# A change to a kernel

A Trainium2 kernel in raw Bass. Each change is traced through the code before it is run; then its result is given, and at the end why.

## The inputs

From the reference program:

~~~python
kernel_name = 'mk_xattn_ffn_d4_seqx_r4_221e99'
~~~

The reference program's inputs, by name, type and shape:

~~~text
x: float32 [16, 256, 256]
ctx_1024: float32 [16, 256, 256]
L0_xattn_w_q: float32 [256, 256]
L0_xattn_w_k: float32 [256, 256]
L0_xattn_w_v: float32 [256, 256]
L0_xattn_w_o: float32 [256, 256]
L0_xattn_b_q: float32 [256]
L0_xattn_b_k: float32 [256]
L0_xattn_b_v: float32 [256]
L0_xattn_b_o: float32 [256]
L0_ffn_w_gate: float32 [1024, 256]
L0_ffn_w_up: float32 [1024, 256]
L0_ffn_w_down: float32 [256, 1024]
L1_xattn_igate_kernel: float32 [768, 4]
L1_xattn_igate_bias: float32 [4]
L1_xattn_fgate_kernel: float32 [768, 4]
L1_xattn_fgate_bias: float32 [4]
L1_xattn_outnorm_scale: float32 [256]
L1_ffn_W: float32 [256, 256]
L1_ffn_Wp: float32 [64, 256]
L1_ffn_bp: float32 [64]
L1_ffn_sim: float32 [64, 4]
L1_ffn_temp: float32 [1]
L1_ffn_Wd0: float32 [1, 256]
L1_ffn_Wu0: float32 [256, 1]
L1_ffn_Wd1: float32 [2, 256]
L1_ffn_Wu1: float32 [256, 2]
L1_ffn_Wd2: float32 [4, 256]
L1_ffn_Wu2: float32 [256, 4]
L1_ffn_Wd3: float32 [8, 256]
L1_ffn_Wu3: float32 [256, 8]
L2_xattn_ln_gamma: float32 [256]
L2_xattn_ln_beta: float32 [256]
L2_xattn_w_q: float32 [256, 1024]
L2_xattn_w_kv: float32 [256, 2048]
L2_xattn_w_out: float32 [1024, 256]
L2_xattn_b_out: float32 [256]
L2_xattn_gate: float32 [1]
L2_ffn_clip_x: float32 [1]
L2_ffn_clip_down: float32 [1]
L2_ffn_w_gate: float32 [704, 256]
L2_ffn_w_up: float32 [704, 256]
L2_ffn_w_down: float32 [256, 704]
L3_xattn_Wq: float32 [256, 256]
L3_xattn_Wk: float32 [256, 256]
L3_xattn_Wv: float32 [256, 256]
L3_xattn_Wo: float32 [256, 256]
L3_ffn_W1: float32 [8, 256, 1024]
L3_ffn_b1: float32 [8, 1024]
L3_ffn_W2: float32 [8, 1024, 256]
L3_ffn_b2: float32 [8, 256]
L3_ffn_Wg: float32 [256, 8]
L3_ffn_bg: float32 [8]
~~~

## The kernel

This version passes the check below. Parts that the changes do not touch are left out, as marked.

~~~python
import itertools
from contextlib import ExitStack
import numpy as np
import concourse.bass as bass
from concourse import mybir
P = 128
B = 16
S = 256
D = 256
TB = S // P
NT = B * TB
KC = D // P
# ... lines 13 to 23 left out
class Core:
    def __init__(self, nc, ctx, dram):
        self.nc, self.dram = nc, dram
        self.X = ctx.enter_context(nc.sbuf_tensor("X", [P, NT, D], F32))
        self.stats = ctx.enter_context(nc.sbuf_tensor("stats", [P, NT, 6], F32))
        self.mean = ctx.enter_context(nc.sbuf_tensor("mean", [P, NT], F32))
        self.rstd = ctx.enter_context(nc.sbuf_tensor("rstd", [P, NT], F32))
# ... lines 31 to 107 stand in the diff
        @block.sync
        def _(sp):
            first = 0
            for i in range(1, len(ended) + 1):
                if i == len(ended) or ended[i] != ended[i - 1] + 1:
                    sp.sem_clear(range(ended[first], ended[i - 1] + 1))
                    first = i
def wide_attention(core, tag, w_q, w_k, w_v, w_o, scale, b_o, gamma, beta, gate):
    nc, X, dram = core.nc, core.X, core.dram
    DH = 64
# ... lines 118 to 134 left out
    with ExitStack() as ctx:
        def sb(name, shape, dt=F32):
            return ctx.enter_context(nc.sbuf_tensor(f"{tag}_{name}", shape, dt))
        def ps(name, shape=(P, 512)):
            return ctx.enter_context(nc.psum_tensor(f"{tag}_{name}", list(shape), F32))
        def sem(name):
            return ctx.enter_context(nc.semaphore(f"{tag}_{name}"))
# ... lines 142 to 165 left out
        small_in = sem("small_in")
        ctx_in = [sem(f"ctx_in{i}") for i in range(2)]
        setup, gate_ready, xn_ready = sem("setup"), sem("gate_ready"), sem("xn_ready")
        full, free = ([sem(f"{n}{i}") for i in range(2)] for n in ("full", "free"))
# ... lines 170 to 175 left out
        N_SMALL = 16 * 5
        def filled(eng, name, b):
# ... lines 178 to 183 stand in the diff
            def load_weights(w, src, done):
                sp.dma_start(w[:, :, :], dram[src].rearrange("(c p) n -> p c n", p=P)).then_inc(done, 16)
            def column(dst, name):
                sp.dma_start(dst, dram[name].rearrange("(c p) -> p c", p=P),
                             allow_slow_non_contiguous=True).then_inc(small_in, 16)
            def load_ctx(b):
                if b >= 2:
                    bank, n = place["v11", b - 2]
                    sp.wait_ge(full[bank], n + 1)
# ... lines 193 to 203 left out
            load_weights(wo, w_o, wo_in)
# ... lines 205 to 207 left out
        def _(pool):
            for n in range(NPAIR * B):
                pool.wait_ge(p_ready, 2 * (n + 1))
                if n >= 2:
                    pool.wait_ge(pv_done, n - 1)
                nc.gpsimd.tensor_tensor(halves_sum[n % 2][:, :, :], probs[n % 2][:, :, 0, :], probs[n % 2][:, :, 1, :],
# ... lines 214 to 219 stand in the diff
            def exp(b, h):
# ... lines 221 to 224 left out
                nc.scalar.activation(probs[i // 2 % 2][:, i % 2, :, :], pT[i % 2][:, :], ACT.Exp, scale=scale).then_inc(p_ready, 1)
            def take_xnT(b):
                src, taken = filled(act, "xnT", b)
                for c in range(KC):
                    ins = nc.scalar.activation(xnT[:, c, :], src[:, c * S:(c + 1) * S], ACT.Identity, bias=bet[:, c:c + 1],
                                               scale=gam[:, c:c + 1])
# ... lines 231 to 247 left out
            for r in range(-2, B + 1):
                for p in range(NPAIR):
# ... lines 250 to 260 left out
                    if 0 <= r < B:
                        exp(r, 2 * p)
# ... lines 263 to 268 stand in the diff
            nc.vector.tensor_copy(sel[:, :, :], sel32[:, :].unsqueeze(2).to_broadcast([P, H, P])).then_inc(setup, 1)
            dve.wait_ge(gate_ready, 1)
            def normalize(b):
                if b:
                    bank, n = place["xnT", b - 1]
                    dve.wait_ge(full[bank], n + 1)
                for j in range(TB):
                    t = TB * b + j
                    nc.vector.tensor_scalar(xn[:, j, :], X[:, t, :], core.mean[:, t:t + 1], core.rstd[:, t:t + 1],
                                            ALU.subtract, ALU.mult).then_inc(xn_ready, 1)
# ... lines 279 to 464 left out
def mlstm(core):
    nc, X, dram = core.nc, core.X, core.dram
# ... lines 467 to 473 left out
    with ExitStack() as ctx:
        def sb(name, shape, dt=F32):
            return ctx.enter_context(nc.sbuf_tensor(f"L1x_{name}", shape, dt))
        def ps(name):
            return ctx.enter_context(nc.psum_tensor(f"L1x_{name}", [P, 512], F32))
        def sem(name):
            return ctx.enter_context(nc.semaphore(f"L1x_{name}"))
# ... lines 481 to 504 left out
        norm, inv, var, lnv, r, tmp, gain = (sb(s, [P, TB * NH]) for s in ("norm", "inv", "var", "lnv", "r", "tmp", "gain"))
# ... lines 506 to 511 left out
        small_in, gates_set, mask_set = sem("small_in"), sem("gates_set"), sem("mask_set")
# ... lines 513 to 524 left out
        hy_ready, hz_ready, x_new = sem("hy_ready"), sem("hz_ready"), sem("x_new")
# ... lines 526 to 531 stand in the diff
                def load_ctx(q):
                    part = slice(q * per, (q + 1) * per)
                    sp.dma_start(ctxT[:, part, :, :].rearrange("p b c s -> p (b c) s"),
                                 dram["ctxT"][part].rearrange("b (c p) s -> p (b c) s", p=P)).then_inc(ctx_in[q], 16)
                sp.dma_start(gk[:, :, :], dram["L1x_gates"].rearrange("(c p) n -> p c n", p=P)).then_inc(small_in, 16)
                load_ctx(0)
                sp.dma_start(centre[:, :], dram["L1x_centre"]).then_inc(small_in, 16)
                for i, name in enumerate(("L1x_fb", "L1x_ib")):
                    sp.dma_start(bias[:, i:i + 1], dram[name].rearrange("(p o) -> p o", o=1),
                                 allow_slow_non_contiguous=True).then_inc(small_in, 16)
# ... lines 542 to 546 left out
            def _(pool):
                for b in range(B):
                    pool.wait_ge(hy_ready, b + 1)
                    if b:
                        pool.wait_ge(x_new, b)
                    nc.gpsimd.tensor_tensor(hz[:, :, :], hy[b % 2][:, :, :].rearrange("p (j h) d -> p j (h d)", j=TB),
                                            scale_row[:, :].unsqueeze(1).to_broadcast([P, TB, D]), ALU.mult)\
                      .then_inc(hz_ready, 1)
                    pool.wait_ge(hz_ready, b + 1)
                    x_b = X[:, TB * b:TB * (b + 1), :]
                    nc.gpsimd.tensor_tensor(x_b, hz[:, :, :], x_b, ALU.add).then_inc(x_new, 1)
# ... lines 558 to 563 stand in the diff
                      .then_inc(xnT_ready, 1)
# ... lines 565 to 567 left out
                nc.scalar.activation(f_tmp[:, :], f_tmp[:, :], ACT.Exp, scale=-1.0).then_inc(f_exp_ready, 1)
                act.wait_ge(f_exp_ready, 1)
                nc.scalar.activation(f_tmp[:, :], f_tmp[:, :], ACT.Ln, bias=1.0).then_inc(f_log_ready, 1)
                act.wait_ge(fm_ready, 1)
                nc.scalar.activation(FM[:, :], FM[:, :], ACT.Exp, scale=-1.0, bias=neg_ib[:, :]).then_inc(E_ready, 1)
# ... lines 573 to 618 left out
            def _(dve):
                def normalize(b):
                    if b >= 2:
                        dve.wait_ge(xT_full, b - 1)
                    for j in range(TB):
                        t = TB * b + j
                        ins = nc.vector.tensor_scalar(xn[b % 2][:, j, :], X[:, t, :], core.mean[:, t:t + 1],
                                                      core.rstd[:, t:t + 1], ALU.subtract, ALU.mult)
                    ins.then_inc(xn_ready, 1)
                def take_v(b):
# ... lines 629 to 634 stand in the diff
                nc.vector.memset(v[:, :, :, :, DH:W1], 1.0).then_inc(cleared, 1)
                dve.wait_ge(small_in, 16 * 6)
                dve.wait_ge(cleared, 1)
                for part in range(2):
                    cols = slice(32 * part, 32 * part + NH)
                    at = gwin[:, :, LEAD + ROWS * part:LEAD + ROWS * part + NH]
# ... lines 641 to 849 left out
def routed_experts(core):
    nc, X, dram = core.nc, core.X, core.dram
# ... lines 852 to 860 left out
    with ExitStack() as ctx:
        def sb(name, shape, dt=F32):
            return ctx.enter_context(nc.sbuf_tensor(f"L3f_{name}", shape, dt))
        def sem(name):
            return ctx.enter_context(nc.semaphore(f"L3f_{name}"))
# ... lines 866 to 882 left out
        first = ExitStack()
        with first:
            def sb1(name, shape, dt=F32):
                return first.enter_context(nc.sbuf_tensor(f"L3f_{name}", shape, dt))
            def sem1(name):
                return first.enter_context(nc.semaphore(f"L3f_{name}"))
            def ps1(name):
                return first.enter_context(nc.psum_tensor(f"L3f_{name}", [P, 512], F32))
# ... lines 891 to 906 left out
            step, d_ready, e_ready, g_ready, chosen_ready, counted, slots_ready, ones_ready, pads_ready = (sem1(s) for s in (
                "step", "d_ready", "e_ready", "g_ready", "chosen_ready", "counted", "slots_ready", "ones_ready",
# ... lines 909 to 914 stand in the diff
                    sp.dma_start(Wg[:, :, :], dram["L3f_Wg"].rearrange("(c p) n -> p c n", p=P)).then_inc(c_in, 16)
                    sp.dma_start(bg[:, :], dram["L3f_bg"].partition_broadcast(P)).then_inc(c_in, 16)
                    sp.dma_start(prefer[:, :], dram["L3f_prefer"].partition_broadcast(P)).then_inc(c_in, 16)
                    sp.dma_start(tri[:, :], dram["L3f_tri"]).then_inc(c_in, 16)
                    sp.dma_start(ids[:, :], dram["L3f_ids"]).then_inc(c_in, 16)
                    sp.dma_start(region_start[:, :], dram["L3f_regions"].partition_broadcast(P)).then_inc(c_in, 16)
                    sp.dma_start(b1[:, :, :], dram["L3f_b1"].rearrange("e (c p) -> p e c", p=P),
                                 allow_slow_non_contiguous=True).then_inc(b1_in, 16)
                    load_expert(sp, 0)
                    load_expert(sp, 1)
                    sp.dma_start(dram["out"].rearrange("b (j p) d -> p (b j) d", p=P), X[:, :, :]).then_inc(out_in, 16)
                @block.scalar
                def _(act):
                    def over_experts(i):
                        ts = slice(TB * first_of[i], TB * (first_of[i] + GROUPS[i]))
                        act.wait_ge(d_ready, 2 * i + 1)
                        nc.scalar.activation(p8[:, ts, :], g[:, ts, :], ACT.Exp).then_inc(e_ready, 1)
                    def over_chosen(i):
# ... lines 933 to 938 stand in the diff
# ... lines 939 to 948 left out
                def _(dve):
                    done = [0]
                    def then_wait(ins):
                        done[0] += 1
                        ins.then_inc(step, 1)
                        dve.wait_ge(step, done[0])
                    tt, red = nc.vector.tensor_tensor, nc.vector.tensor_reduce
# ... lines 956 to 1019 left out
                    def finish():
# ... lines 1021 to 1033 left out
                        then_wait(tt(pad_rank[:, :, :], pos[:, 0:TB, :], every(region_start), ALU.subtract))
                        then_wait(tt(pad_at[:, :, :], pad_rank[:, :, :], every(small), ALU.mult))
                        then_wait(tt(pad_at[:, :, :], ids[:, 0:TB].unsqueeze(2).to_broadcast([P, TB, E]), pad_at[:, :, :],
                                     ALU.subtract))
                        then_wait(tt(pad_rank[:, :, :], pad_rank[:, :, :], every(cnt), ALU.subtract))
                        then_wait(nc.vector.scalar_tensor_tensor(
                            pad_rank[:, :, :], pad_rank[:, :, :], float(TRASH), both[:, 0:TB, :], ALU.add, ALU.mult))
                        then_wait(tt(pad_rank[:, :, :], pad_rank[:, :, :], every(small), ALU.mult))
                        then_wait(tt(pad_at[:, :, :], pad_at[:, :, :], pad_rank[:, :, :], ALU.add))
# ... lines 1043 to 1048 stand in the diff
                    nc.vector.memset(pad_rows[:, :, :], 0.0)
# ... lines 1050 to 1110 left out
                def _(pool):
                    for i, nb in enumerate(GROUPS):
                        pool.wait_ge(slots_ready, 2 * i + 2)
                        for t in range(TB * first_of[i], TB * (first_of[i] + nb)):
                            for k in range(2):
                                pool.indirect_dma_start(gathered, bass.IndirectOffsetOnAxis(ap=slot[k][:, t:t + 1], axis=0),
                                                        XN[:, t, :], None).then_inc(scattered, 16)
                    pool.wait_ge(pads_ready, 1)
                    pool.wait_ge(scattered, 16 * 2 * NT)
# ... lines 1120 to 1155 left out
                def _(sp):
                    def load_rows(index):
                        sp.dma_start(xg[:, :, :], gathered.rearrange("(t j p) d -> t p j d", p=P, j=TB)[bass.ds(index, 1)]
                                     .rearrange("o p j d -> p (o j) d")).then_inc(xg_in, 16)
                    for e in range(E):
                        lo, n = expert_range(sp, e)
                        sp.wait_ge(pads_in[e % 2] if e else added, 16 * TB * max(1, (e + 1) // 2))
                        with sp.Fori(0, n) as i:
                            sp.wait_ge(T_full, lo + i + 1)
                            sp.wait_ge(meta_taken, lo + i + 1)
                            load_rows(i + REGION * e)
                    sp.wait_ge(T_full, lo + n + 1)
                    sp.wait_ge(meta_taken, lo + n + 1)
                    load_rows(0)
# ... lines 1170 to 1288 left out
def ternary_ffn(core):
    nc, X, dram = core.nc, core.X, core.dram
# ... lines 1291 to 1293 left out
    with ExitStack() as ctx:
        def sb(name, shape, dt=F32):
            return ctx.enter_context(nc.sbuf_tensor(f"L0f_{name}", shape, dt))
        def ps(name, cols=512):
            return ctx.enter_context(nc.psum_tensor(f"L0f_{name}", [P, cols], F32))
        def sem(name):
            return ctx.enter_context(nc.semaphore(f"L0f_{name}"))
# ... lines 1301 to 1304 left out
        shift = sb("shift", [P, NT])
# ... lines 1306 to 1315 left out
        shift_ready, xn_ready, step, sums_taken, sums_ready = (sem(s) for s in (
            "shift_ready", "xn_ready", "step", "sums_taken", "sums_ready"))
# ... lines 1318 to 1320 left out
            "xr_ready", "aT_full", "aT_ready", "g_ready", "u_ready", "sg_ready"))
# ... lines 1322 to 1327 stand in the diff
                for i, name in enumerate(("L0f_wg", "L0f_wu")):
                    sp.dma_start(w32[i][:, :].rearrange("p (c n) -> p c n", c=KC),
                                 dram[name].rearrange("(c p) n -> p c n", p=P)).then_inc(w_in[i], 16)
                sp.dma_start(w32[2][:, :].rearrange("p (c n) -> p c n", c=FC),
                             dram["L0f_wd"].rearrange("(c p) n -> p c n", p=P)).then_inc(w_in[2], 16)
            @block.scalar
            def _(act):
# ... lines 1335 to 1345 left out
                def silu(t):
# ... lines 1347 to 1349 left out
                    nc.scalar.activation(sg[t % 2][:, :], pG[:, :], ACT.Silu, scale=dqg[:, t:t + 1]).then_inc(sg_ready, 1)
                def scale_h(t):
# ... lines 1352 to 1354 left out
                    nc.scalar.activation(hr[t % 2][:, :], h[t % 2][:, :], ACT.Copy, bias=ROUND, scale=hqs[:, t:t + 1])\
                      .then_inc(hr_ready, 1)
                def take_hT(t):
                    act.wait_ge(hT_full, t + 1)
# ... lines 1359 to 1364 stand in the diff
                                               scale=core.rstd[:, t:t + 1])
# ... lines 1366 to 1368 left out
                for i in range(3):
                    nc.scalar.activation(w32[i][:, :], w32[i][:, :], ACT.Copy, bias=ROUND, scale=wscale[:, i:i + 1])\
# ... lines 1371 to 1391 left out
            def _(dve):
                done = [0]
                def then_wait(ins):
# ... lines 1395 to 1400 stand in the diff
                def largest(g):
# ... lines 1402 to 1504 left out
def routed_low_rank(core):
    nc, X, dram = core.nc, core.X, core.dram
# ... lines 1507 to 1513 left out
    with ExitStack() as ctx:
        def sb(name, shape, dt=F32):
            return ctx.enter_context(nc.sbuf_tensor(f"L1f_{name}", shape, dt))
        def ps(name):
            return ctx.enter_context(nc.psum_tensor(f"L1f_{name}", [P, 512], F32))
        def sem(name):
            return ctx.enter_context(nc.semaphore(f"L1f_{name}"))
# ... lines 1521 to 1526 left out
        shift = sb("shift", [P, NT])
# ... lines 1528 to 1530 left out
        root, fac, top, total = (sb(name, [P, NT]) for name in ("root", "fac", "top", "total"))
# ... lines 1532 to 1537 left out
        cleared, shift_ready, step = sem("cleared"), sem("shift_ready"), sem("step")
# ... lines 1539 to 1542 left out
        root_ready, logits_taken, d_ready, e_ready, wide_ready = (sem(s) for s in (
            "root_ready", "logits_taken", "d_ready", "e_ready", "wide_ready"))
        w_full, zw_ready, y_full, x_new = (sem(s) for s in ("w_full", "zw_ready", "y_full", "x_new"))
        def tiles(g):
# ... lines 1547 to 1552 stand in the diff
                sp.dma_start(WpdT[:, :, :], dram["L1f_WpdT"].rearrange("(c p) n -> p c n", p=P)).then_inc(gates_in, 16)
                sp.dma_start(bp[:, :], dram["L1f_bp"].rearrange("(p o) -> p o", o=1),
                             allow_slow_non_contiguous=True).then_inc(gates_in, 16)
                sp.dma_start(sim[:, :], dram["L1f_sim"]).then_inc(gates_in, 16)
                sp.dma_start(temp[:, :], dram["L1f_temp"].partition_broadcast(P)).then_inc(gates_in, 16)
                sp.dma_start(prefer[:, :], dram["L1f_prefer"].partition_broadcast(P)).then_inc(gates_in, 16)
                sp.dma_start(WT[:, :, :], dram["L1f_WT"].rearrange("(c p) n -> p c n", p=P)).then_inc(base_in, 16)
                sp.wait_ge(cleared, 1)
                sp.dma_start(WuT[0:E * R, :], dram["L1f_WuT"]).then_inc(base_in, 16)
            @block.scalar
            def _(act):
                def normalize(b):
                    if b >= 2:
                        act.wait_ge(xT_full, b - 1)
                    for j in range(TB):
                        t = TB * b + j
                        ins = nc.scalar.activation(xn[b % 2][:, j, :], X[:, t, :], ACT.Identity, bias=shift[:, t:t + 1],
                                                   scale=core.rstd[:, t:t + 1])
# ... lines 1571 to 1583 left out
                def lengths(g):
                    act.wait_ge(l_full, GROUP * (g + 1))
                    nc.scalar.activation(root[:, tiles(g)], shown(g)[:, :, E], ACT.Sqrt).then_inc(root_ready, 1)
# ... lines 1587 to 1592 stand in the diff
                act.wait_ge(sim_sum, 1)
                nc.scalar.activation(sim_n[:, :], pP[0][0:PROJ, 0:E], ACT.Sqrt).then_inc(sim_root, 1)
                act.wait_ge(temp_min, 1)
                nc.scalar.activation(temp[:, :], temp[:, :], ACT.Exp).then_inc(temp_ready, 1)
# ... lines 1597 to 1609 left out
            def _(dve):
                done = [0]
                def then_wait(ins):
                    done[0] += 1
                    ins.then_inc(step, 1)
                    dve.wait_ge(step, done[0])
# ... lines 1616 to 1634 left out
                def weigh(g):
                    ts = tiles(g)
# ... lines 1637 to 1649 left out
                def residual(b):
# ... lines 1651 to 1653 left out
                      .then_inc(x_new, 1)
# ... lines 1655 to 1660 stand in the diff
                for i in range(2):
# ... lines 1662 to 1747 left out
def int8_ffn(core):
    nc, X, dram = core.nc, core.X, core.dram
# ... lines 1750 to 1754 left out
    with ExitStack() as ctx:
        def sb(name, shape, dt=F32):
            return ctx.enter_context(nc.sbuf_tensor(f"L2f_{name}", shape, dt))
# ... lines 1758 to 1762 left out
        shift = sb("shift", [P, NT])
        top, top_one, clip = sb("top", [P, 2]), sb("top_one", [1, 2]), sb("clip", [P, 2])
        sx, inv_sx, sh, inv_sh = (sb(name, [P, 1]) for name in ("sx", "inv_sx", "sh", "inv_sh"))
        block1 = ExitStack()
        with block1:
            def sb1(name, shape, dt=F32):
                return block1.enter_context(nc.sbuf_tensor(f"L2f_{name}", shape, dt))
            def ps1(name):
                return block1.enter_context(nc.psum_tensor(f"L2f_{name}", [P, 512], F32))
            def sem1(name):
                return block1.enter_context(nc.semaphore(f"L2f_{name}"))
# ... lines 1774 to 1782 left out
            clip_in, sig_ready, shift_ready, step, xt_ready, xabs_ready = (sem1(s) for s in (
                "clip_in", "sig_ready", "shift_ready", "step", "xt_ready", "xabs_ready"))
            wr_ready, wT_full, wT_taken, diag_ready, row_ready = (sem1(s) for s in (
                "wr_ready", "wT_full", "wT_taken", "diag_ready", "row_ready"))
# ... lines 1787 to 1792 stand in the diff
                    for i, name in enumerate(("L2f_wg", "L2f_wu", "L2f_wd")):
                        sp.dma_start(w32[i][:, :, :], dram[name].rearrange("(c p) n -> p c n", p=P)).then_inc(w_in[i], 16)
                    for i, name in enumerate(("L2f_clip_x", "L2f_clip_down")):
# ... lines 1796 to 1801 stand in the diff
                    for g in range(4):
                        if g >= 2:
                            act.wait_ge(xabs_ready, g - 1)
                        for t in range(GT * g, GT * (g + 1)):
                            ins = nc.scalar.activation(xt[g % 2][:, t - GT * g, :], X[:, t, :], ACT.Identity,
                                                       bias=shift[:, t:t + 1], scale=core.rstd[:, t:t + 1])
                        ins.then_inc(xt_ready, 1)
                    for n, (i, q) in enumerate(groups):
# ... lines 1810 to 1814 left out
                def _(dve):
                    done = [0]
                    def then_wait(ins):
# ... lines 1818 to 1823 stand in the diff
                    def largest(g):
# ... lines 1825 to 1979 left out
                def _(pool):
                    for k in range(B):
                        pool.wait_ge(up_ready, k + 1)
                        pool.wait_ge(sg_ready, NG * (k + 1))
                        nc.gpsimd.tensor_tensor(hT[:, 2 * LAST:FC, k * S:(k + 1) * S], up[:, :, :], sg[:, 2 * LAST:FC, :],
                                                ALU.mult).then_inc(last_ready, 1)
# ... lines 1986 to 2019 left out
        with block3:
# ... lines 2021 to 2036 left out
            with nc.Block() as block:
# ... lines 2038 to 2099 left out
                def _(pool):
                    for k in range(B):
                        x_b = X[:, TB * k:TB * (k + 1), :]
                        pool.wait_ge(y_taken, k + 1)
                        nc.gpsimd.tensor_tensor(x_b, x_b, yt[k % 2][:, :, :], ALU.add).then_inc(x_new, 1)
                @block.tensor
                def _(pe):
                    pe.wait_ge(top_ready, 1)
                    nc.tensor.transpose(pR[0:1, 0:P], top[:, 1:2], core.ident[:, :]).then_inc(topT_ready, 1)
                    pe.wait_ge(one_ready, 1)
                    nc.tensor.matmul(pR[:, 384:385], ones[0:1, :], top_one[:, 1:2], start=True, stop=True)\
                      .then_inc(all_ready, 1)
                    for k in range(B):
                        pe.wait_ge(lower_ready, k + 1)
                        pe.wait_ge(upper_ready, k + 1)
                        if k >= 2:
                            pe.wait_ge(y_taken, k - 1)
                        for j in range(TB):
                            for cc in range(FC):
# ... lines 2119 to 2125 stand in the diff
    E4 = 4
# ... lines 2127 to 2130 left out
    K_TERMS = tuple((t, 1, part) for t, part in enumerate((0, 0, 0, 1, 1, 1, 2)))
# ... lines 2132 to 2153 left out
    with ExitStack() as ctx:
        def sb(name, shape, dt=F32):
            return ctx.enter_context(nc.sbuf_tensor(f"{tag}_{name}", shape, dt))
        def ps(name, shape=(P, 512)):
            return ctx.enter_context(nc.psum_tensor(f"{tag}_{name}", list(shape), F32))
        def sem(name):
            return ctx.enter_context(nc.semaphore(f"{tag}_{name}"))
# ... lines 2161 to 2166 left out
        shift = sb("shift", [P, NT])
# ... lines 2168 to 2186 left out
        small_in = sem("small_in")
# ... lines 2188 to 2190 left out
        shift_ready, ones_rows, cleared, setup, xn_ready = (sem(n) for n in (
            "shift_ready", "ones_rows", "cleared", "setup", "xn_ready"))
        full, free = ([sem(f"{n}{i}") for i in range(2)] for n in ("full", "free"))
# ... lines 2194 to 2202 left out
        N_SMALL = 16 * sum(1 for x in (b_q, b_k, b_v, b_o) if x)
        def filled(eng, name, b):
# ... lines 2205 to 2210 stand in the diff
            def load_weights(w, src, done):
                sp.dma_start(w[:, :, :], dram[src].rearrange("(c p) n -> p c n", p=P)).then_inc(done, 16)
            def column(dst, name):
                sp.dma_start(dst, dram[name].rearrange("(c p) -> p c", p=P),
                             allow_slow_non_contiguous=True).then_inc(small_in, 16)
            def load_ctx(b):
                if b >= 4:
                    bank, n = place["v", b - 4]
                    sp.wait_ge(full[bank], n + 1)
# ... lines 2220 to 2224 left out
            def load(stack, saved_dram, terms, b):
# ... lines 2226 to 2229 left out
            def restack(b):
# ... lines 2231 to 2240 left out
                sp.wait_ge(q_saved, 16 * (b + 1))
# ... lines 2242 to 2247 stand in the diff
            if b_k:
# ... lines 2249 to 2254 stand in the diff
                sp.dma_start(bo_row[:, :], dram[b_o].partition_broadcast(P)).then_inc(small_in, 16)
            load_ctx(1)
            if w_v:
                load_weights(wv, w_v, wv_in)
            load_weights(wo, w_o, wo_in)
# ... lines 2260 to 2264 left out
        def _(pool):
# ... lines 2266 to 2293 left out
            for r in range(-3, B):
                for t in range(HALVES):
# ... lines 2296 to 2304 left out
                    if t == 6 and b_o and r >= 0:
                        add_bias(r)
# ... lines 2307 to 2315 stand in the diff
                for j in range(TB):
                    t = TB * b + j
                    ins = nc.scalar.activation(xn[:, j, :], X[:, t, :], ACT.Identity, bias=shift[:, t:t + 1],
                                               scale=core.rstd[:, t:t + 1])
# ... lines 2320 to 2363 left out
            def take_mT(b):
# ... lines 2365 to 2367 left out
                nc.scalar.activation(m_parts[0][b % 2][:, :], src[0:H, 0:S], ACT.Copy, scale=-1.0).then_inc(m_hi, 1)
# ... lines 2369 to 2374 left out
            def inverse(b, g):
                n = 2 * b + g
                act.wait_ge(pv_done, 2 * (n + 1))
# ... lines 2378 to 2387 stand in the diff
                    if t == 1 and 0 <= r + 3 < B:
# ... lines 2389 to 2403 left out
                    if t == 7 and 0 < r + 5 < B:
# ... lines 2405 to 2412 stand in the diff
            for i in range(2):
                nc.vector.memset(mx[i][:, :, :], 0.0)
            nc.vector.memset(ones[:, :], 1.0).then_inc(cleared, 1)
            dve.wait_ge(cleared, 1)
# ... lines 2417 to 2422 stand in the diff
                dve.wait_ge(k_hi, b + 1)
                bank, _ = place["k", b]
                src, taken = pM[bank], free[bank]
                if b_k:
                    for c in range(CH):
                        ins = nc.vector.scalar_tensor_tensor(k_rest[:, c, :], src[:, c * S:(c + 1) * S], bk_col[:, c:c + 1],
                                                             k_parts[:, c, 0, :], ALU.add, ALU.subtract)
                else:
                    ins = nc.vector.tensor_tensor(k_rest[:, :, :], src[:, :].rearrange("p (c s) -> p c s", c=CH),
                                                  k_parts[:, :, 0, :], ALU.subtract)
# ... lines 2433 to 2479 left out
            def residual(b):
                src, taken = filled(dve, "out", b)
                if b_o:
# ... lines 2483 to 2485 left out
            def statistics(b):
                bank, n = place["out", b]
                dve.wait_ge(free[bank], n + 1)
                for j in range(TB):
# ... lines 2490 to 2495 stand in the diff
                        maximum(b, i)
# ... lines 2497 to 2512 left out
        def _(pe):
# ... lines 2514 to 2589 left out
            def times_v(b, quad):
# ... lines 2591 to 2605 left out
                for e in range(E4):
                    i = H * b + E4 * quad + e
                    ins = nc.tensor.matmul(pO[g][32 * e:32 * (e + 1), S:2 * S], ones[:, u * DH:(u + 2) * DH],
                                           halves[i // 2 % (RING // 2)][:, i % 2, :], start=False, stop=u == 1,
# ... lines 2610 to 2615 stand in the diff
                    for e in range(2):
# ... lines 2617 to 2625 left out
    return ap.rearrange("p o d -> p (o d)")
# ... lines 2627 to 2652 stand in the diff
    from concourse.bass_utils import run_bass_kernel_spmd as run
# ... lines 2654 to 2696 left out
    dram = {n: nc.dram_tensor(f"in_{n}", x.shape, mybir.dt.from_np(x.dtype), kind="ExternalInput").ap()
            for n, x in arrays.items()}
# ... lines 2699 to 2702 left out
~~~

## The check

Each version is built for the chip and then run in the instruction-level simulator with its race detector on. The run must end, and the outputs must be finite and agree with the reference within bounds. A version can fail by a data race, a semaphore race, a deadlock, NaN or inf, wrong values, a read of memory that it has not written, or a refusal by the build. The simulator fills memory that was never written with NaN and refuses most reads of bytes that still belong to an earlier tile.

## Change 1, to the kernel above

~~~diff
--- before.py
+++ after.py
@@ -31,77 +31,51 @@
         self.ident = ctx.enter_context(nc.sbuf_tensor("ident", [P, P], F32))
         self.ident_b = ctx.enter_context(nc.sbuf_tensor("ident_b", [P, P], BF16))
         self.zeros = ctx.enter_context(nc.sbuf_tensor("zero_row", [P, D], F32))
-def load_residual(core):
-    nc, X, stats = core.nc, core.X, core.stats
-    with ExitStack() as ctx:
-        x_in = [ctx.enter_context(nc.semaphore(f"x_in{q}")) for q in range(4)]
-        ident_in = ctx.enter_context(nc.semaphore("ident_in"))
-        x_view = core.dram["x"].rearrange("b (j p) d -> p (b j) d", p=P)
-        quarter = NT // 4
-        with nc.Block() as block:
-            @block.sync
-            def _(sp):
-                for q in range(4):
-                    part = slice(q * quarter, (q + 1) * quarter)
-                    sp.dma_start(X[:, part, :], x_view[:, part, :]).then_inc(x_in[q], 16)
-                sp.dma_start(core.ident[:, :], core.dram["ident"]).then_inc(ident_in, 16)
-            @block.vector
-            def _(dve):
-                nc.vector.memset(core.zeros[:, :], 0.0)
-                dve.wait_ge(ident_in, 16)
-                nc.vector.tensor_copy(core.ident_b[:, :], core.ident[:, :])
-                for q in range(4):
-                    dve.wait_ge(x_in[q], 16)
-                    for t in range(q * quarter, (q + 1) * quarter):
-                        nc.vector.bn_stats(stats[:, t, :], X[:, t, :])
-def norm_params(core, tag, eps=1e-5, second_eps=None):
-    nc, stats, mean, rstd = core.nc, core.stats, core.mean, core.rstd
-    with ExitStack() as ctx:
-        def sb(name):
-            return ctx.enter_context(nc.sbuf_tensor(f"{tag}_{name}", [P, NT], F32))
-        half_diff, var, root, tmp, first = sb("half_diff"), sb("norm_var"), sb("root"), sb("tmp"), sb("first_rstd")
-        step = ctx.enter_context(nc.semaphore(f"{tag}_step"))
-        var_ready = ctx.enter_context(nc.semaphore(f"{tag}_var_ready"))
-        root_ready = ctx.enter_context(nc.semaphore(f"{tag}_root_ready"))
-        rounds = [(eps, rstd)] if second_eps is None else [(eps, first), (second_eps, rstd)]
-        with nc.Block() as block:
-            @block.scalar
-            def _(act):
-                for r in range(len(rounds)):
-                    act.wait_ge(var_ready, r + 1)
-                    nc.scalar.activation(root[:, :], var[:, :], ACT.Sqrt).then_inc(root_ready, 1)
-            @block.vector
-            def _(dve):
-                done = [0]
-                def then_wait(ins):
-                    done[0] += 1
-                    ins.then_inc(step, 1)
-                    dve.wait_ge(step, done[0])
-                mean_e, m2_e, mean_o, m2_o = stats[:, :, 1], stats[:, :, 2], stats[:, :, 4], stats[:, :, 5]
-                then_wait(nc.vector.tensor_tensor(mean[:, :], mean_e, mean_o, ALU.add))
-                then_wait(nc.vector.tensor_scalar(mean[:, :], mean[:, :], 0.5, None, ALU.mult))
-                then_wait(nc.vector.tensor_tensor(half_diff[:, :], mean_e, mean_o, ALU.subtract))
-                then_wait(nc.vector.scalar_tensor_tensor(half_diff[:, :], half_diff[:, :], 0.25, half_diff[:, :],
-                                                         ALU.mult, ALU.mult))
-                then_wait(nc.vector.tensor_tensor(var[:, :], m2_e, m2_o, ALU.add))
-                then_wait(nc.vector.scalar_tensor_tensor(var[:, :], var[:, :], 1.0 / D, half_diff[:, :],
-                                                         ALU.mult, ALU.add))
-                for r, (add, result) in enumerate(rounds):
-                    if r:
-                        then_wait(nc.vector.tensor_tensor(var[:, :], half_diff[:, :], first[:, :], ALU.mult))
-                        then_wait(nc.vector.tensor_tensor(var[:, :], var[:, :], first[:, :], ALU.mult))
-                    else:
-                        then_wait(nc.vector.tensor_copy(half_diff[:, :], var[:, :]))
-                    then_wait(nc.vector.tensor_scalar(var[:, :], var[:, :], add, None, ALU.add))
-                    nc.vector.tensor_copy(tmp[:, :], var[:, :]).then_inc(var_ready, 1)
-                    dve.wait_ge(root_ready, r + 1)
-                    then_wait(nc.vector.reciprocal(result[:, :], root[:, :]))
-                    then_wait(nc.vector.tensor_tensor(tmp[:, :], result[:, :], result[:, :], ALU.mult))
-                    then_wait(nc.vector.tensor_tensor(tmp[:, :], tmp[:, :], var[:, :], ALU.mult))
-                    then_wait(nc.vector.tensor_scalar(tmp[:, :], tmp[:, :], -0.5, 1.5, ALU.mult, ALU.add))
-                    then_wait(nc.vector.tensor_tensor(result[:, :], result[:, :], tmp[:, :], ALU.mult))
-                if second_eps is not None:
-                    then_wait(nc.vector.tensor_tensor(rstd[:, :], rstd[:, :], first[:, :], ALU.mult))
+class Norm:
+    def __init__(self, core, ctx, tag, eps=1e-5, second_eps=None):
+        nc = core.nc
+        self.nc, self.stats, self.mean, self.rstd = nc, core.stats, core.mean, core.rstd
+        half, raw, safe, log, first = (ctx.enter_context(nc.sbuf_tensor(f"{tag}_stats_{n}", [P, NT], F32))
+                                       for n in ("half", "raw", "safe", "log", "first"))
+        self.half, self.raw, self.safe, self.log, self.first = half, raw, safe, log, first
+        self.step, self.var_ready, self.log_ready, self.root_ready = (
+            ctx.enter_context(nc.semaphore(f"{tag}_stats_{n}")) for n in ("step", "var_ready", "log_ready", "root_ready"))
+        self.rounds = [(eps, self.rstd)] if second_eps is None else [(eps, first), (second_eps, self.rstd)]
+        self.steps = self.asked = self.answered = 0
+    def on_scalar(self, act, ts=slice(0, NT)):
+        for _, result in self.rounds:
+            self.answered += 1
+            act.wait_ge(self.var_ready, self.answered)
+            self.nc.scalar.activation(self.log[:, ts], self.safe[:, ts], ACT.Ln).then_inc(self.log_ready, 1)
+            act.wait_ge(self.log_ready, self.answered)
+            self.nc.scalar.activation(result[:, ts], self.log[:, ts], ACT.Exp, scale=-0.5).then_inc(self.root_ready, 1)
+    def on_vector(self, dve, ts=slice(0, NT)):
+        tt, ts_op, stt = self.nc.vector.tensor_tensor, self.nc.vector.tensor_scalar, self.nc.vector.scalar_tensor_tensor
+        mean, rstd, half, raw, safe, first = (t[:, ts] for t in (self.mean, self.rstd, self.half, self.raw, self.safe,
+                                                                 self.first))
+        mean_e, m2_e, mean_o, m2_o = (self.stats[:, ts, i] for i in (1, 2, 4, 5))
+        def then_wait(*made):
+            for ins in made:
+                ins.then_inc(self.step, 1)
+            self.steps += len(made)
+            dve.wait_ge(self.step, self.steps)
+        then_wait(tt(mean, mean_e, mean_o, ALU.add), tt(half, mean_e, mean_o, ALU.subtract), tt(raw, m2_e, m2_o, ALU.add))
+        then_wait(ts_op(mean, mean, 0.5, None, ALU.mult), stt(half, half, 0.25, half, ALU.mult, ALU.mult))
+        then_wait(stt(raw, raw, 1.0 / D, half, ALU.mult, ALU.add))
+        for r, (add, full) in enumerate(self.rounds):
+            result = full[:, ts]
+            if r:
+                then_wait(tt(raw, raw, first, ALU.mult))
+                then_wait(tt(raw, raw, first, ALU.mult))
+            ts_op(safe, raw, add, None, ALU.add).then_inc(self.var_ready, 1)
+            self.asked += 1
+            dve.wait_ge(self.var_ready, self.asked)
+            dve.wait_ge(self.root_ready, self.asked)
+            then_wait(stt(half, result, -0.5, safe, ALU.mult, ALU.mult))
+            then_wait(tt(half, half, result, ALU.mult))
+            then_wait(stt(result, half, 1.5, result, ALU.add, ALU.mult))
+        if len(self.rounds) == 2:
+            then_wait(tt(rstd, rstd, first, ALU.mult))
 def reuse_semaphores(core):
     ended = sorted(core.nc.released_uncleared_semaphores)
     with core.nc.Block() as block:
@@ -178,6 +152,7 @@
             bank, n = place[name, b]
             eng.wait_ge(full[bank], n + 1)
             return pM[bank], free[bank]
+        params = Norm(core, ctx, tag, second_eps=1e-5)
         block = ctx.enter_context(nc.Block())
         @block.sync
         def _(sp):
@@ -214,6 +189,7 @@
                                         ALU.add).then_inc(halved, 1)
         @block.scalar
         def _(act):
+            params.on_scalar(act)
             act.wait_ge(small_in, N_SMALL)
             nc.scalar.activation(gate_col, gate_col, ACT.Tanh).then_inc(gate_ready, 1)
             nc.scalar.preload_act_table_set("natural_log_exp_and_others")
@@ -263,6 +239,7 @@
                         exp(r, 2 * p + 1)
         @block.vector
         def _(dve):
+            params.on_vector(dve)
             nc.vector.memset(ones[:, :], 1.0)
             nc.vector.memset(nm[:, :, :, :], 0.0)
             dve.wait_ge(small_in, N_SMALL)
@@ -526,6 +503,7 @@
         per = B // QUEUES
         def per_head(t):
             return t.rearrange("p j h w -> p (j h) w")
+        params = Norm(core, ctx, "L1x")
         with nc.Block() as block:
             @block.sync
             def _(sp):
@@ -558,6 +536,7 @@
             @block.scalar
             def _(act):
                 nc.scalar.preload_act_table_set("natural_log_exp_and_others")
+                params.on_scalar(act)
                 for b in range(B):
                     act.wait_ge(xT_full, b + 1)
                     nc.scalar.activation(xnT[:, b, :, :], pX[b % 2][:, :].rearrange("p (c s) -> p c s", c=KC), ACT.Copy)\
@@ -629,6 +608,7 @@
                     dve.wait_ge(v_full, b + 1)
                     nc.vector.tensor_copy(per_head(v[:, b, :, :, :])[:, :, 0:DH],
                                           pV[b % 2][:, :].rearrange("p (g d) -> p g d", d=DH)).then_inc(v_ready, 1)
+                params.on_vector(dve)
                 normalize(0)
                 nc.vector.memset(gwin[:, :, :], 0.0)
                 nc.vector.memset(M_lo[:, :], 0.0)
@@ -909,6 +889,7 @@
                 "pads_ready"))
             group_of = [i for i, nb in enumerate(GROUPS) for _ in range(nb)]
             first_of = [sum(GROUPS[:i]) for i in range(len(GROUPS))]
+            params = Norm(core, first, "L3f")
             with nc.Block() as block:
                 @block.sync
                 def _(sp):
@@ -933,6 +914,7 @@
                         ts = slice(TB * first_of[i], TB * (first_of[i] + GROUPS[i]))
                         act.wait_ge(d_ready, 2 * i + 2)
                         nc.scalar.activation(p2[:, ts], p2[:, ts], ACT.Exp).then_inc(e_ready, 1)
+                    params.on_scalar(act)
                     for b in range(B):
                         act.wait_ge(xT_full, b + 1)
                         if b >= 2:
@@ -1043,6 +1025,7 @@
                         then_wait(tt(pad_at[:, :, :], pad_at[:, :, :], every(last), ALU.add))
                         nc.vector.tensor_copy(pad_slot[:, :, :].rearrange("p e j -> p j e"), pad_at[:, :, :])\
                           .then_inc(pads_ready, 1)
+                    params.on_vector(dve)
                     normalize(0)
                     normalize(1)
                     nc.vector.memset(ones[:, :], 1.0)
@@ -1322,6 +1305,7 @@
         h_ready, habs_ready, hstep_ready, hqs_ready, hr_ready = (sem(s) for s in (
             "h_ready", "habs_ready", "hstep_ready", "hqs_ready", "hr_ready"))
         hT_full, hT_ready, y_full, x_new = (sem(s) for s in ("hT_full", "hT_ready", "y_full", "x_new"))
+        params = Norm(core, ctx, "L0f")
         with nc.Block() as block:
             @block.sync
             def _(sp):
@@ -1359,6 +1343,7 @@
                     if t >= 2:
                         act.wait_ge(y_full, t - 1)
                     nc.scalar.activation(hT[t % 2][:, :], pH[:, :], ACT.Copy, bias=-ROUND).then_inc(hT_ready, 1)
+                params.on_scalar(act)
                 act.wait_ge(shift_ready, 1)
                 for t in range(NT):
                     ins = nc.scalar.activation(XN[:, t, :], X[:, t, :], ACT.Identity, bias=shift[:, t:t + 1],
@@ -1395,6 +1380,7 @@
                     done[0] += 1
                     ins.then_inc(step, 1)
                     dve.wait_ge(step, done[0])
+                params.on_vector(dve)
                 nc.vector.scalar_tensor_tensor(shift[:, :], core.mean[:, :], -1.0, core.rstd[:, :], ALU.mult, ALU.mult)\
                   .then_inc(shift_ready, 1)
                 nc.vector.memset(ones[:, :], 1.0)
@@ -1547,6 +1533,7 @@
             return slice(GT * g, GT * (g + 1))
         def shown(g):
             return pL[g % 2][:, 0:GT * SHOWN].rearrange("p (t e) -> p t e", e=SHOWN)
+        params = Norm(core, ctx, "L1f")
         with nc.Block() as block:
             @block.sync
             def _(sp):
@@ -1587,6 +1574,7 @@
                 def exponents(g):
                     act.wait_ge(d_ready, g + 1)
                     nc.scalar.activation(e4[:, tiles(g), :], l4[:, tiles(g), :], ACT.Exp).then_inc(e_ready, 1)
+                params.on_scalar(act)
                 act.wait_ge(shift_ready, 1)
                 normalize(0)
                 normalize(1)
@@ -1655,6 +1643,7 @@
                     dve.wait_ge(x_new, b + 1)
                     for j in range(TB):
                         nc.vector.bn_stats(core.stats[:, TB * b + j, :], X[:, TB * b + j, :])
+                params.on_vector(dve)
                 nc.vector.scalar_tensor_tensor(shift[:, :], core.mean[:, :], -1.0, core.rstd[:, :], ALU.mult, ALU.mult)\
                   .then_inc(shift_ready, 1)
                 nc.vector.memset(ones[:, :], 1.0)
@@ -1787,6 +1776,7 @@
             top_ready, topT_ready, one_ready, all_ready, rstd_scaled = (sem1(s) for s in (
                 "top_ready", "topT_ready", "one_ready", "all_ready", "rstd_scaled"))
             groups = [(i, q) for i in range(3) for q in range(3)]
+            params = Norm(core, block1, "L2f")
             with nc.Block() as block:
                 @block.sync
                 def _(sp):
@@ -1796,6 +1786,7 @@
                         sp.dma_start(clip[:, i:i + 1], dram[name].partition_broadcast(P)).then_inc(clip_in, 16)
                 @block.scalar
                 def _(act):
+                    params.on_scalar(act)
                     act.wait_ge(clip_in, 32)
                     nc.scalar.activation(clip[:, :], clip[:, :], ACT.Sigmoid).then_inc(sig_ready, 1)
                     act.wait_ge(shift_ready, 1)
@@ -1818,6 +1809,7 @@
                         done[0] += 1
                         ins.then_inc(step, 1)
                         dve.wait_ge(step, done[0])
+                    params.on_vector(dve)
                     nc.vector.scalar_tensor_tensor(shift[:, :], core.mean[:, :], -1.0, core.rstd[:, :], ALU.mult, ALU.mult)\
                       .then_inc(shift_ready, 1)
                     nc.vector.memset(ones[:, :], 1.0)
@@ -2119,7 +2111,8 @@
                                 ins = nc.tensor.matmul(pY[k % 2][:, j * D:(j + 1) * D], hq[k % 2][:, cc, j * P:(j + 1) * P],
                                                        wd[:, cc, :], start=cc == 0, stop=cc == FC - 1)
                         ins.then_inc(y_ready, 1)
-def narrow_attention(core, tag, w_q, w_k, w_v, w_o, scale, b_q=None, b_k=None, b_v=None, b_o=None):
+def narrow_attention(core, tag, w_q, w_k, w_v, w_o, scale, b_q=None, b_k=None, b_v=None, b_o=None,
+                     groups=((0, B),), first=False):
     nc, X, dram = core.nc, core.X, core.dram
     DH = 16
     CH = 2
@@ -2205,6 +2198,11 @@
             bank, n = place[name, b]
             eng.wait_ge(full[bank], n + 1)
             return pM[bank], free[bank]
+        params = Norm(core, ctx, tag)
+        measured = sem("measured")
+        x_in = [sem(f"x_in{g}") for g in range(len(groups))]
+        ident_in, ident_ready = sem("ident_in"), sem("ident_ready")
+        x_view = dram["x"].rearrange("b (j p) d -> p (b j) d", p=P)
         block = ctx.enter_context(nc.Block())
         @block.sync
         def _(sp):
@@ -2242,6 +2240,13 @@
                 load(q_stack[b % STACKS], q_dram[b % 2], Q_TERMS, b)
                 sp.wait_ge(k_saved, 16 * (b + 1))
                 load(k_stack[b % STACKS], k_dram[b % 2], K_TERMS, b)
+            def load_x(g):
+                part = slice(TB * groups[g][0], TB * groups[g][1])
+                if first:
+                    sp.dma_start(X[:, part, :], x_view[:, part, :]).then_inc(x_in[g], 16)
+            load_x(0)
+            if first:
+                sp.dma_start(core.ident[:, :], dram["ident"]).then_inc(ident_in, 16)
             load_weights(wq, w_q, wq_in)
             if b_q:
                 column(bq_col, b_q)
@@ -2249,6 +2254,8 @@
                 column(bk_col, b_k)
             load_ctx(0)
             load_weights(wk, w_k, wk_in)
+            for g in range(1, len(groups)):
+                load_x(g)
             if b_v:
                 sp.dma_start(bv_row[:, :], dram[b_v].partition_broadcast(P)).then_inc(small_in, 16)
             if b_o:
@@ -2307,9 +2314,11 @@
         @block.scalar
         def _(act):
             nc.scalar.preload_act_table_set("natural_log_exp_and_others")
-            if N_SMALL:
-                act.wait_ge(small_in, N_SMALL)
+            def measure(g):
+                params.on_scalar(act, slice(TB * groups[g][0], TB * groups[g][1]))
             def normalize(b):
+                if b in [g[0] for g in groups]:
+                    act.wait_ge(shift_ready, [g[0] for g in groups].index(b) + 1)
                 if b:
                     bank, n = place["xnT", b - 1]
                     act.wait_ge(full[bank], n + 1)
@@ -2378,10 +2387,14 @@
                 nc.scalar.activation(ln_sum[g][:, :], pO[g][:, S:2 * S], ACT.Ln).then_inc(ln_ready, 1)
                 act.wait_ge(ln_ready, n + 1)
                 nc.scalar.activation(inv[g][:, :], ln_sum[g][:, :], ACT.Exp, scale=-1.0).then_inc(inv_ready, 1)
-            act.wait_ge(shift_ready, 1)
+            measure(0)
             normalize(0)
+            if N_SMALL:
+                act.wait_ge(small_in, N_SMALL)
             for r in range(-4, B + 1):
                 for t in range(HALVES):
+                    if t == 7 and 0 < r + 5 < len(groups):
+                        measure(r + 5)
                     if 0 <= r < B:
                         exp(r, 2 * t)
                         exp(r, 2 * t + 1)
@@ -2405,8 +2418,21 @@
                         normalize(r + 5)
         @block.vector
         def _(dve):
-            nc.vector.scalar_tensor_tensor(shift[:, :], core.mean[:, :], -1.0, core.rstd[:, :], ALU.mult, ALU.mult)\
-              .then_inc(shift_ready, 1)
+            def measure(g):
+                ts = slice(TB * groups[g][0], TB * groups[g][1])
+                if first:
+                    dve.wait_ge(x_in[g], 16)
+                    for t in range(ts.start, ts.stop):
+                        ins = nc.vector.bn_stats(core.stats[:, t, :], X[:, t, :])
+                    ins.then_inc(measured, 1)
+                    dve.wait_ge(measured, g + 1)
+                params.on_vector(dve, ts)
+                nc.vector.scalar_tensor_tensor(shift[:, ts], core.mean[:, ts], -1.0, core.rstd[:, ts], ALU.mult, ALU.mult)\
+                  .then_inc(shift_ready, 1)
+            if first:
+                nc.vector.memset(core.zeros[:, :], 0.0)
+            else:
+                measure(0)
             nc.vector.memset(k_stack[0][96:P, :, :], 1.0).then_inc(ones_rows, 1)
             for i in range(2):
                 nc.vector.memset(v[i][:, :, :, :], 0.0)
@@ -2417,6 +2443,10 @@
             nc.vector.memset(ones[:, DH:2 * DH], 0.0).then_inc(setup, 1)
             for i in range(1, STACKS):
                 nc.vector.memset(k_stack[i][96:P, :, :], 1.0).then_inc(ones_rows, 1)
+            if first:
+                measure(0)
+                dve.wait_ge(ident_in, 16)
+                nc.vector.tensor_copy(core.ident_b[:, :], core.ident[:, :]).then_inc(ident_ready, 1)
             if N_SMALL:
                 dve.wait_ge(small_in, N_SMALL)
             def rest_k(b):
@@ -2490,6 +2520,8 @@
                     nc.vector.bn_stats(core.stats[:, TB * b + j, :], X[:, TB * b + j, :])
             for r in range(-4, B + 1):
                 for t in range(HALVES):
+                    if t == 7 and 0 < r + 5 < len(groups):
+                        measure(r + 5)
                     if t == 4 and 0 <= r + 3 < B:
                         rest_k(r + 3)
                     for b, i in scores_at(r, t):
@@ -2610,6 +2642,8 @@
                                            skip_group_check=True)
                 ins.then_inc(pv_done, 1)
             pe.wait_ge(setup, 1)
+            if first:
+                pe.wait_ge(ident_ready, 1)
             for r in range(-4, B + 1):
                 for t in range(HALVES):
                     scores = scores_at(r, t)
@@ -2627,26 +2661,18 @@
 def build(nc, dram):
     with ExitStack() as ctx:
         core = Core(nc, ctx, dram)
-        load_residual(core)
-        norm_params(core, "L0x_norm")
-        narrow_attention(core, "L0x", "L0_wq", "L0_wk", "L0_wv", "L0_wo", 0.25, "L0_bq", "L0_bk", "L0_bv", "L0_bo")
-        norm_params(core, "L0f_norm")
+        narrow_attention(core, "L0x", "L0_wq", "L0_wk", "L0_wv", "L0_wo", 0.25, "L0_bq", "L0_bk", "L0_bv", "L0_bo",
+                         groups=((0, 2), (2, 6), (6, 10), (10, B)), first=True)
         ternary_ffn(core)
         reuse_semaphores(core)
-        norm_params(core, "L1x_norm")
         mlstm(core)
-        norm_params(core, "L1f_norm")
         routed_low_rank(core)
         reuse_semaphores(core)
-        norm_params(core, "L2x_norm", second_eps=1e-5)
         wide_attention(core, "L2x", "L2_wq", "L2_wk", "L2_wv", "L2_wo", 0.125, "L2_bo", "L2_gamma", "L2_beta", "L2_gate")
         reuse_semaphores(core)
-        norm_params(core, "L2f_norm")
         int8_ffn(core)
         reuse_semaphores(core)
-        norm_params(core, "L3x_norm")
         narrow_attention(core, "L3x", "L3_wq", "L3_wk", None, "L3_wo", 0.25)
-        norm_params(core, "L3f_norm")
         routed_experts(core)
 def kernel(**inputs):
     import concourse.bacc as bacc
~~~

### Trace

1. The diff in order.
- `load_residual` and `norm_params` go; class `Norm` comes: five [P, 32] F32 tensors, four semaphores, `on_scalar`, `on_vector`.
- `wide_attention`: `Norm(..., second_eps=1e-5)`, one call at the head of ACT and of DVE.
- `mlstm`, `routed_experts`, `ternary_ffn`, `routed_low_rank`, `int8_ffn`: one `Norm` each, called on ACT and DVE before first use.
- `narrow_attention`: arguments `groups`, `first`; semaphores `measured`, `x_in`, `ident_in`, `ident_ready`; SP loads X by group and `ident`; ACT and DVE `measure`; PE waits `ident_ready`.
- `build`: the separate calls go; L0x gets groups (0,2), (2,6), (6,10), (10,16).

2. `Norm` arithmetic, one round. `mean = (mean_e + mean_o) * 0.5`; `half = 0.25 * diff * diff`; `raw = (m2_e + m2_o)/D + half`; `safe = raw + eps`. ACT gives `exp(-0.5 * ln(safe))`. DVE forms `half = result * -0.5 * safe`, multiplies by `result`, then `(half + 1.5) * result`: the same Newton step as before, which squares a small table error. Since `safe` is at least eps, Ln gets no zero. The values agree.

3. Two rounds, L2x. The removed code kept the variance in `half_diff`; does the new one lose it when Newton overwrites `half`? Round 1 uses `raw`, which Newton never writes: raw * first * first + 1e-5. The end multiplies rstd by first. Nothing is lost.

4. Handshake with numbers. DVE: `.then_inc(self.var_ready, 1)`, then waits var_ready 1 and root_ready 1. ACT: waits var_ready 1, Ln, `log_ready` 1, waits it, Exp, `root_ready` 1. In round 1 DVE rewrites `safe` only after root_ready 1, and ACT rewrites `log` only after var_ready 2, itself after root_ready 1. Each semaphore is incremented by one engine only.

5. `step` takes three increments before the first wait (3), two before the next (5), then 6. The three write mean, half and raw with no overlap; the pair works on mean and half separately. The DVE page of the Trainium skill says program order does not make a same-engine read after write safe; every dependent pair here has a wait between.

6. Removed block barriers: who writes mean and rstd before other engines read? L2x, L1x and L3f normalize on DVE itself, after the last `then_wait`. L0f, L1f and L2f normalize on ACT behind `act.wait_ge(shift_ready, 1)`; `shift` is made by DVE after rstd is finished, so that wait covers rstd too. Stats come from the preceding layer's block, which ends before this one. Hidden readers of mean or rstd on other engines are not printed.

7. First layer, X. SP issues load_x(0), ident, wq, columns, load_ctx(0) (its wait needs b >= 4), wk, then groups 1 to 3, with no wait shown on the way. Each group has its own semaphore, so no completion count is shared. DVE waits `x_in[g]` at 16, runs bn_stats over tiles 0..3, 4..11, 12..19, 20..31, and waits `measured` 1, 2, 3, 4. The increment sits on the last bn_stats; the PSUM page states VectorE is strict FIFO.

8. When is each group ready? `measure(r + 5)` at t == 7 runs for r = -4, -3, -2: groups 1, 2, 3. ACT calls `normalize(r + 5)` later in the t == 7 trip: r = -4 gives batch 1 (group 0), r = -3 batch 2, waiting shift_ready 2 from r = -4, r = 1 batch 6 waiting 3, r = 5 batch 10 waiting 4. All those increments lie earlier. ACT's X read follows DVE's x_in wait through shift_ready.

9. Can the coupling deadlock? ACT at (r, 7) waits for DVE at (r, 7), and the reverse for root_ready. DVE must reach t 7 without needing ACT work from t 7 or later. The printed one is rest_k(r + 3) at t 4, waiting `k_hi` b + 1; where ACT increments k_hi is left out. Within a schedule ACT, DVE, PE and Pool walk in the same (r, t) order, nothing printed points backwards. The opening is clean: before measure(0) DVE waits only on its own `cleared`, and ACT waits only on var_ready.

10. Does X change before it is measured? Pool `add_bias(r)` at t == 6, r >= 0, may write X. Groups are all measured by r = -2, and DVE's residual and `statistics(b)` come after the measures on its queue. Pool's ordering lines are left out; any order after ACT's normalize of that batch carries the DMA and bn_stats order with it.

11. ident and zeros. DVE waits ident_in 16, copies to ident_b, increments ident_ready; PE waits ident_ready 1 before its loop, which orders both identities. `core.zeros` is memset before the instruction that increments `setup`, which PE also awaits. Both are written before the PE loop starts.

12. L3x with the default ((0, 16),): load_x(0) does nothing, measure(0) runs at DVE's head, `0 < r + 5 < 1` never holds, and shift_ready 1 is awaited at batch 0. `small_in` now follows normalize(0), which reads no bias column.

13. Resources. SBUF grows by 5 * 32 * 4 = 640 bytes per partition while a layer lives. Semaphores per window: L0 swaps 5 + 3 + 3 for 11 + 4, so plus 4; the last swaps 6 for 8 + 4, plus 6. The architecture page gives 256 per core; neither total can be formed here. Names carry `_stats_`, so no printed name collides. Ln and Exp table placement is the build's work for each activation.

14. Weighing. No certain fault appears. The riskiest new access is ACT's read of X, shift and rstd for groups 1 to 3, closed by `act.wait_ge(shift_ready, ...index(b) + 1)`. Remaining doubts are the unseen semaphore total and unseen ACT order around the new rendezvous. The forecast is a pass.

Verdict before the run: it passes the check (chance of passing: 80 in 100).

### Result

The version passed the check.

## Why change 1 passed

A near version failed with a data race:

~~~text
RaceCondition: Single-core race (core 0)
READ(X) without proper synchronization with prior op WRITE(X) that updates L3x_x_in0 to 16, but this READ only waited on L3x_x_in0 >= 0 since its last clear or decrement (17 increments before that are not counted). The prior op is SDMA packets on HWDGE queue of SP (qSPDynamicHW) engines 0,1,2,3,4,5,6,7,8,9,10,11,12,13,14,15 (#271 on engine 0).
Prior Instruction I-23099 :  SP DMACopy out=[dt.float32@X_set:[[8192, 128], [256, 32], [1, 256]]] in=[dt.float32@in_x_set:[[256, 128], [32768, 32], [1, 256]]] queue=qSPDynamicHW mode=Copy oob_is_err=True cce_op=AluOpType.bypass single_packet=False ant_dge_precooked=True  update:S[L3x_x_in0]+=16
[cut]
~~~

From that version to this one (the hunks that bear on the fault; 4 others are left out):

~~~diff
--- before.py
+++ after.py
@@ -2113,5 +2113,5 @@
                         ins.then_inc(y_ready, 1)
 def narrow_attention(core, tag, w_q, w_k, w_v, w_o, scale, b_q=None, b_k=None, b_v=None, b_o=None,
-                     groups=((0, B),), load=False):
+                     groups=((0, B),), first=False):
     nc, X, dram = core.nc, core.X, core.dram
     DH = 16
@@ -2243,8 +2243,8 @@
             def load_x(g):
                 part = slice(TB * groups[g][0], TB * groups[g][1])
-                if load:
+                if first:
                     sp.dma_start(X[:, part, :], x_view[:, part, :]).then_inc(x_in[g], 16)
             load_x(0)
-            if load:
+            if first:
                 sp.dma_start(core.ident[:, :], dram["ident"]).then_inc(ident_in, 16)
             load_weights(wq, w_q, wq_in)
@@ -2421,5 +2421,5 @@
             def measure(g):
                 ts = slice(TB * groups[g][0], TB * groups[g][1])
-                if load:
+                if first:
                     dve.wait_ge(x_in[g], 16)
                     for t in range(ts.start, ts.stop):
~~~

The easiest break is the choice of which attention call loads X. SP's `load_x` and DVE's `measure` must agree, and both test the parameter: `if first:`. In the L3x call `first` keeps its default False. SP issues no copy into X, DVE takes no `dve.wait_ge(x_in[g], 16)`, and X keeps the residual stream of the earlier layers. No printed line inside `narrow_attention` rebinds `first`.

The near version named that parameter `load`, while SP's function also holds `def load(stack, saved_dram, terms, b)`. The deciding rule is Python scoping, seen in the code: inside that function and `load_x`, `load` means the nested function, which is always true. In DVE's function it is still the parameter, False for L3x. So SP copied the input over X and nothing waited.

The message fits: an SP DMACopy from `in_x_set` covers 128 partitions and all 32 tiles, matching the default group (0, 16). It updates `L3x_x_in0` to 16, and the READ(X) waited on that semaphore only for >= 0. The reader is cut off; it is likely ACT's `normalize`. In L0x both meanings were true, so the wait stood there. Even with a wait, the copy would have replaced L3x's residual (not run).

On a chip. No chip run of this version is shown, and a pass in the simulator leaves that open.

The trace in hindsight. The forecast was right. Step 12 decided it: for L3x "load_x(0) does nothing". That is true of this code, but the step never asked whether the flag's name is rebound inside an engine function, the one risk the near version met.

Step 9 is false in "ACT waits only on var_ready": `on_scalar` also waits `log_ready`, and `normalize(0)` waits `shift_ready` 1. Step 13 is false in "Names carry `_stats_`": that holds for Norm's tensors and semaphores, while `measured`, `x_in0`, `ident_in` and `ident_ready` carry only the layer tag. Its "while a layer lives" is also too wide: in `int8_ffn` the `Norm` is entered on `block1`, which closes before `with block3:`.

Steps 6, 9, 10 and 13 left points to lines not printed: other readers of mean and rstd, the `k_hi` increment, Pool's order and the semaphore total. The pass settles these for the simulator and build only.

To carry over. When a new flag parameter is tested inside nested engine functions, check each of them for a local definition of the same name, since one engine may then take the branch while another does not.
